# A change to a kernel

A Trainium2 kernel in raw Bass for eight cores. Each change is traced through the code before it is run; then its result is given, and at the end why.

## The inputs

From the reference program:

~~~python
kernel_name = 'mk_seq_postln_d2_jaxref_r8_e6acd0'
~~~

The reference program's inputs, by name, type and shape, before any split over the cores:

~~~text
L0_attn_x: float32 [16, 256, 256]
L0_attn_Wqkv: float32 [768, 256]
L0_attn_Wproj: float32 [256, 256]
L0_ffn_gate_w: float32 [704, 256]
L0_ffn_up_w: float32 [704, 256]
L0_ffn_down_w: float32 [256, 704]
L0_ffn_gate_s: float32 [704]
L0_ffn_up_s: float32 [704]
L0_ffn_down_s: float32 [256]
L1_attn_W_qkv: float32 [8192, 256]
L1_attn_W_z: float32 [4096, 256]
L1_attn_W_a: float32 [32, 256]
L1_attn_W_b: float32 [32, 256]
L1_attn_conv_w: float32 [8192, 1, 4]
L1_attn_A_log: float32 [32]
L1_attn_dt_bias: float32 [32]
L1_attn_norm_w: float32 [128]
L1_attn_W_out: float32 [256, 4096]
L1_ffn_gate_W_packed: int32 [2048, 128]
L1_ffn_gate_scales: float32 [2048, 8]
L1_ffn_up_W_packed: int32 [2048, 128]
L1_ffn_up_scales: float32 [2048, 8]
L1_ffn_down_W_packed: int32 [256, 1024]
L1_ffn_down_scales: float32 [256, 64]
~~~

## The kernel

This version passes the check below. Parts that the changes do not touch are left out, as marked.

~~~python
from contextlib import ExitStack
import concourse.bass as bass
from concourse import mybir
P = 128
F32 = mybir.dt.float32
F32R = mybir.dt.float32r
F16 = mybir.dt.float16
F8 = mybir.dt.float8e4
I32 = mybir.dt.int32
U8 = mybir.dt.uint8
SIGNS = 0x80808080 - (1 << 32)
ALU = mybir.AluOpType
# ... lines 13 to 16 left out
def idle_products(nc, to, weights, columns, n):
    for _ in range(n):
        nc.tensor.matmul(to, weights, columns, start=True, stop=True)
class Norm:
    def __init__(self, ctx, nc, name, tiles, groups=1, strided=False):
        def sb(what, shape):
            return ctx.enter_context(nc.sbuf_tensor(f"{name}_{what}", shape, F32))
        self.tiles, self.groups, self.strided = tiles, groups, strided
# ... lines 25 to 29 left out
        self.s_step, self.s_rstd, self.s_xn, self.s_turned, self.s_high, self.s_low = (ctx.enter_context(nc.semaphore(f"{name}_{n}")) for n in names)
    def tile(self, u, k):
        return k * self.groups + u if self.strided else u * self.tiles + k
    def part(self, columns, u):
        if self.strided:
            return columns.rearrange("p a (k g c) -> p (a k) g c", g=self.groups, c=P)[:, :, u, :]
        n = self.tiles * P
        return columns[:, :, u * n:u * n + n]
    def vector_stats(self, nc, dve, X, u):
        for k in range(self.tiles):
            last = nc.vector.bn_stats(self.stats[:, u, k, :], X[:, self.tile(u, k), :])
        last.then_inc(self.s_step, 1)
    def vector_var(self, nc, dve, u):
        dve.wait_ge(self.s_step, u * 3 + 1)
        for k in range(self.tiles):
            last = nc.vector.bn_aggr(self.mv[:, u, k, :], self.stats[:, u, k, :])
        last.then_inc(self.s_step, 1)
        dve.wait_ge(self.s_step, u * 3 + 2)
        nc.vector.tensor_scalar(self.var[:, u, :], self.mv[:, u, :, 1], LN_EPS, None, ALU.add).then_inc(self.s_step, 1)
    def gpsimd_rstd(self, nc, pool, mhalf, u):
        pool.wait_ge(self.s_step, u * 3 + 3)
        nc.gpsimd.tensor_tensor(self.rstd[:, u, :], self.var[:, u, :], mhalf[:, 0:self.tiles], ALU.pow).then_inc(self.s_rstd, 1)
    def vector_rows(self, nc, dve, X, u):
        dve.wait_ge(self.s_rstd, u + 1)
        for k in range(self.tiles):
            row = X[:, self.tile(u, k), :]
            nc.vector.tensor_scalar(row, row, self.mv[:, u, k, 0:1], self.rstd[:, u, k:k + 1], ALU.subtract, ALU.mult).then_inc(self.s_xn, 1)
    def tensor(self, nc, pe, X, pair, ident, u, odd_even):
        step = self.groups * P if self.strided else P
        for k in range(self.tiles):
            pe.wait_ge(self.s_xn, u * self.tiles + k + 1)
            for kk in range(2):
                cols = slice(kk, 256, 2) if odd_even else slice(kk * P, kk * P + P)
                last = nc.tensor.transpose(pair[:, kk, k * step:k * step + P], X[:, self.tile(u, k), cols], ident[:, :])
        last.then_inc(self.s_turned, 1)
    def scalar(self, nc, act, pair, XH, u, XT=None):
        act.wait_ge(self.s_turned, u + 1)
        if XT is not None:
            nc.scalar.activation(self.part(XT, u), self.turned(pair), ACT.Copy)
        nc.scalar.activation(self.part(XH, u), self.turned(pair), ACT.Copy).then_inc(self.s_high, 1)
    def vector_low(self, nc, dve, pair, XH, XL, u):
        dve.wait_ge(self.s_high, u + 1)
        nc.vector.tensor_tensor(self.part(XL, u), self.turned(pair), self.part(XH, u), ALU.subtract).then_inc(self.s_low, 1)
    def turned(self, pair):
        return self.part(pair, 0) if self.strided else pair
def softmax_attention(nc, c, X, XT, XH, XL, xT, w_qkv, w_proj, NB, constants, later, s_later, packed, values, to_scale):
# ... lines 76 to 78 left out
    with ExitStack() as ctx:
        def sb(name, shape, dt=F32):
            return ctx.enter_context(nc.sbuf_tensor("sa_" + name, shape, dt))
        bank = ctx.enter_context(nc.psum_tensor("sa_banks", [P, 8, 512], F32))
# ... lines 83 to 89 left out
        S = sb("scores", [P, 4, 384])
# ... lines 91 to 96 left out
        norm = Norm(ctx, nc, "sa_norm", 2, groups=2)
# ... lines 98 to 101 left out
        ctx.callback(nc.all_engine_barrier)
        ctx.callback(nc.clear_and_free_semaphores, list(s.values()))
# ... lines 104 to 146 left out
        def _(sp):
            sp.dma_start(w[:, :, 0:512], w_qkv[:, :, 0:512]).then_inc(s["qk_loaded"], 16)
            sp.dma_start(XT[:, :, 0:256], xT[:, :, 0:256]).then_inc(s["qk_loaded"], 16)
# ... lines 150 to 152 left out
            sp.dma_start(XT[:, :, 256:512], xT[:, :, 256:512]).then_inc(s["rest_loaded"], 16)
# ... lines 154 to 183 left out
        def _(pe):
            t = nc.tensor
            def project(b, k, name, at):
                for ct in range(2):
                    for kk in range(2):
                        o = k * 256 + ct * P
                        last = t.matmul(bank[:, at, ct * 256:ct * 256 + 256], w[:, kk, o:o + P], XT[:, kk, b * 256:b * 256 + 256], start=kk == 0, stop=kk == 1)
                last.then_inc(s[name], 1)
# ... lines 192 to 197 left out
            def score(n):
                b, ct, e, pair = heads(n)
                at = banks("score", n)
# ... lines 201 to 222 left out
            def turn(k):
                b, ct = divmod(k, 2)
                at = banks("turn", k)[0]
# ... lines 226 to 232 left out
            def cross(n):
                b, ct, e, pair = heads(n)
                at = banks("weigh", n)
# ... lines 236 to 270 left out
            def out_turn(b):
                at = banks("out_turn", b)[0]
# ... lines 273 to 279 left out
            def out_project(b):
                at = banks("out_project", b)[0]
# ... lines 282 to 287 left out
                last.then_inc(s["projected"], 1)
                if b:
                    pe.wait_ge(s["sums_kept"], UNITS // 2)
                    idle(2)
                    pe.wait_ge(norm.s_step, 3 * b + 1)
                    idle(2)
            def idle(n):
                idle_products(nc, bank[:, SUMS, 0:256], w[:, 0, 0:P], w[:, 1, 0:256], n)
            def turn_rows(b):
                pe.wait_ge(*before("turn_rows", b))
                norm.tensor(nc, pe, X, rows_turned(b), c["ident"], b, False)
# ... lines 299 to 308 left out
        def _(act):
            a = nc.scalar
            a.preload_act_table(ACT.Exp)
            def keep_q(b):
                act.wait_ge(s["q_done"], b + 1)
                for e in range(2):
                    a.activation(qz[:, b, :, e, :], bank[:, SUMS, :].rearrange("p (k t) -> p k t", k=2), ACT.Copy, scale=c["parity"][:, e:e + 1]).then_inc(s["q_kept"], 1)
# ... lines 316 to 320 left out
            def keep_v(b, at):
# ... lines 322 to 324 left out
                a.activation(V[:, b, :, :, 0:16], bank[:, at, :].rearrange("p (k h d) -> p k h d", k=2, d=16), ACT.Copy).then_inc(s["v_kept"], 1)
# ... lines 326 to 335 left out
            def weigh(j):
                if j < UNITS:
# ... lines 338 to 340 left out
                    at = banks("weigh", j)[0]
                    a.activation(ET[:, j % ETS, :, 0:384], bank[:, at:at + 2, 0:384], ACT.Exp, scale=-1.0).then_inc(s["exps"], 1)
                if j % 2 and 3 <= j <= UNITS + 1:
# ... lines 344 to 347 left out
                    a.activation(OT[:, g % 2, :], bank[:, SUMS, 0:256], ACT.Copy).then_inc(s["sums_kept"], 1)
            def out_turn(b):
                act.wait_ge(s["ao_turned"], b + 1)
                if b:
                    act.wait_ge(s["projected"], b)
                a.activation(aoT[:, :, :], bank[:, banks("out_turn", b)[0], :].rearrange("p (k t) -> p k t", k=2), ACT.Copy).then_inc(s["aoT"], 1)
# ... lines 354 to 361 left out
        def _(dve):
            v = nc.vector
            def score(n):
                b, ct, e, pair = heads(n)
                at = banks("score", n)
# ... lines 367 to 395 left out
            def out_project(b):
                if b == 0:
                    dve.wait_ge(s_later, 16 * len(later))
                dve.wait_ge(s["projected"], b + 1)
                rows = X[:, b * 2:b * 2 + 2, :]
                v.tensor_tensor(rows, bank[:, banks("out_project", b)[0], :].rearrange("p (t e) -> p t e", t=2), rows, ALU.add).then_inc(s["res"], 1)
                dve.wait_ge(s["res"], b + 1)
                norm.vector_stats(nc, dve, X, b)
                norm.vector_var(nc, dve, b)
            def turn_rows(b):
                norm.vector_rows(nc, dve, X, b)
            def low_rows(b):
                norm.vector_low(nc, dve, rows_turned(b), XH, XL, b)
# ... lines 409 to 412 left out
            v.memset(c["mhalf"][:, :], -0.5)
# ... lines 414 to 416 left out
            v.tensor_copy(c["ident16"][:, :], c["ident"][:, :])
# ... lines 418 to 424 left out
def gated_ffn(nc, name, c, X, XT, XH, XL, wgu, wd, scaled_by, sizes, func, gate_scale, up_scale, odd_even, out, s_stored, ahead=None, ready=None):
    IT = len(sizes)
    LAG, RING, HRING = 2, 4, 3
    whole_scale = 1.0 if scaled_by is None else Unpack.SCALE
    first_col = [sum(sizes[:i]) for i in range(IT)]
    with ExitStack() as ctx:
        def sb(what, shape, dt=F32):
            return ctx.enter_context(nc.sbuf_tensor(f"{name}_{what}", shape, dt))
        bank = ctx.enter_context(nc.psum_tensor(name + "_banks", [P, 8, 512], F32))
        gact = sb("gate_act", [P, 2, 512])
        h = sb("inter", [P, 2, 512])
# ... lines 436 to 446 stand in the diff
            guw, dnw = sb("gate_up_weights", [P, 2, 4, P]), sb("down_weights", [P, 2, 256])
        def stored(i):
            o, m = first_col[i], sizes[i]
            if scaled_by is None:
                return wgu[:, :, :, o:o + m].rearrange("p a k n -> p (a k) n"), wd[0:m, i, :]
            return wgu[:, :, :, o:o + m], wd[:, i % 2, i // 2 * 256:i // 2 * 256 + 256]
        def whole(i):
            return stored(i) if scaled_by is None else (guw[:, i % 2, :, :], dnw[:, i % 2, :])
        def high_low(i):
            if i < READY:
                return [x[:, i, :].rearrange("p (k n) -> p k n", k=4) for x in ready]
            return wH[:, i % RING, :, :], wL[:, i % RING, :, :]
        def rest_of_weights(engine, nc_engine, i):
# ... lines 460 to 464 left out
            if i >= READY:
                nc_engine.tensor_tensor(wL[:, i % RING, :, 0:m], gu, wH[:, i % RING, :, 0:m], ALU.subtract)
            nc_engine.tensor_tensor(dL[0:m, i % RING, :], dn, dH[0:m, i % RING, :], ALU.subtract).then_inc(s["w_low"], 1)
        @block.gpsimd
        def _(pool):
            g = nc.gpsimd
            for i in range(IT):
                if scaled_by is None:
# ... lines 473 to 482 left out
                    if i >= READY:
                        by = scales[:, 0:2, o:o + P].unsqueeze(2).to_broadcast([P, 2, 2, P])
                        g.tensor_tensor(guw[:, i % 2, :, :].rearrange("p (a k) n -> p a k n", a=2), gu, by, ALU.mult)
                    g.tensor_tensor(dnw[:, i % 2, :], dn, scales[:, 2, i // 2 * 256:i // 2 * 256 + 256], ALU.mult).then_inc(s["w_scaled"], 1)
            if ahead is not None:
# ... lines 488 to 495 stand in the diff
                for k in range(2):
                    sp.wait_ge(norm.s_xn, 2 * k + 2)
                    sp.dma_start(out[:, 2 * k:2 * k + 2, :], X[:, 2 * k:2 * k + 2, :]).then_inc(s_stored, 16)
                sp.wait_ge(s_stored, 32)
        @block.tensor
        def _(pe):
            t = nc.tensor
            def down(i):
# ... lines 504 to 506 left out
                    pe.wait_ge(s["w_low"], i + 1)
                for tt in range(4):
                    for k, (a, b) in enumerate(((hH, dH), (hH, dL), (hL, dH))):
                        last = t.matmul(bank[:, 4 + tt, 0:256], a[0:m, i % HRING, tt * P:tt * P + P], b[0:m, i % RING, :],
                                        start=i == 0 and k == 0, stop=i == IT - 1 and k == 2)
                    if i == IT - 1 and tt % 2:
# ... lines 513 to 520 stand in the diff
                    pe.wait_ge(s["w_high"], i + 1)
                for a, b, what, free in ((0, 0, "gated", "gate_kept"), (1, 2, "upped", "inter")):
                    if i >= 2:
                        pe.wait_ge(s[free], i - 1)
                        if m < P:
                            pe.sem_inc(s["passed"], 1)
                    n = 0
                    for w, x in ((whi, XH), (whi, XL), (wlo, XH)):
                        if w is wlo and i >= READY:
                            pe.wait_ge(s["w_low"], i + 1)
                        for kk in range(2):
                            last = t.matmul(bank[0:m, b + i % 2, :], w[:, 2 * a + kk, 0:m], x[:, kk, :], start=n == 0, stop=n == 5)
                            n += 1
                    last.then_inc(s[what], 1)
                if i >= LAG:
# ... lines 536 to 551 stand in the diff
            def split(i):
                m = sizes[i]
                gu, dn = whole(i)
                if scaled_by is not None:
                    act.wait_ge(s["w_scaled"], i + 1)
                if i >= RING:
                    act.wait_ge(s["down"], i - RING + 1)
                if i >= READY:
                    a.activation(wH[:, i % RING, :, 0:m], gu, ACT.Copy)
                a.activation(dH[0:m, i % RING, :], dn, ACT.Copy).then_inc(s["w_high"], 1)
            def high(i):
# ... lines 563 to 566 left out
                a.activation(hH[0:m, i % HRING, :], h[0:m, i % 2, :], ACT.Copy).then_inc(s["h_high"], 1)
            for i in range(2):
                split(i)
            for i, m in enumerate(sizes):
# ... lines 571 to 573 left out
                scale = whole_scale if gate_scale is None else gate_scale[0:m, i:i + 1]
                a.activation(gact[0:m, i % 2, :], bank[0:m, i % 2, :], func, scale=scale).then_inc(s["gate_kept"], 1)
                if i + 2 < IT:
                    split(i + 2)
                high(i)
                if ahead is not None and i == IT - 2:
# ... lines 580 to 588 stand in the diff
            def low(i):
                m = sizes[i]
                dve.wait_ge(s["h_high"], i + 1)
                if i >= HRING:
                    dve.wait_ge(s["down"], i - HRING + 1)
                v.tensor_tensor(hL[0:m, i % HRING, :], h[0:m, i % 2, :], hH[0:m, i % HRING, :], ALU.subtract).then_inc(s["h_low"], 1)
            if scaled_by is not None:
                for i in range(2):
                    rest_of_weights(dve, v, i)
            for i, m in enumerate(sizes):
# ... lines 599 to 603 left out
                if up_scale is None:
# ... lines 605 to 607 left out
                ins.then_inc(s["inter"], 1)
                if scaled_by is not None and i + 2 < IT:
                    rest_of_weights(dve, v, i + 2)
                low(i)
            for half in range(2):
# ... lines 613 to 626 stand in the diff
    def __init__(self, ctx, nc, packed, values):
        self.nc, self.packed, self.n = nc, packed, len(packed)
        self.words = ctx.enter_context(nc.sbuf_tensor("up_words", [P, self.n, 2048], I32))
        self.bytes = ctx.enter_context(nc.sbuf_tensor("up_bytes", [P, self.n, 512], I32))
        self.part = ctx.enter_context(nc.sbuf_tensor("up_parts", [P, 2, 512], I32))
        self.values = values
        names = ["loaded%d" % k for k in range(self.n)] + "joined parts made".split()
        self.s = {k: ctx.enter_context(nc.semaphore("s_up_" + k)) for k in names}
# ... lines 635 to 640 left out
    def vector(self, dve, i):
        v, s, (k, op) = self.nc.vector, self.s, divmod(i, self.OPS)
        four, a, b = self.bytes[:, k, :], self.part[:, 0, :], self.part[:, 1, :]
# ... lines 644 to 660 left out
K, Q, V0, V1 = range(4)
LEVELS = 7
TURNS = LEVELS - 1
class Decays:
    def __init__(self, ctx, nc, c, XT, w_ab, ab_rows, bank, spare, nbeta, NT, scratch):
        self.nc, self.c, self.XT, self.bank, self.nbeta, self.NT = nc, c, XT, bank, nbeta, NT
        self.tmp = spare[:, 0, 0:4 * NT * 32].rearrange("p (k t h) -> p k t h", k=4, t=NT)
        self.cols = spare[:, 1, 0:NT * 32]
        self.turned = ctx.enter_context(nc.sbuf_tensor("decay_rows", [P, P], F32))
        self.w, self.row = w_ab, ab_rows
        self.scratch, self.s_scratch = scratch
        self.s = {k: ctx.enter_context(nc.semaphore("s_ab_" + k)) for k in ("projected", "scalar", "vector", "cast", "turned", "kept")}
        self.ab = bank[:, 0, 0:NT * 64].rearrange("p (t n) -> p t n", n=64)
        self.first = bank[:, 1:3, :].rearrange("p b (j t) -> p (b j) t", j=2)
    def sync_store(self, sp):
        sp.wait_ge(self.s["kept"], 1)
# ... lines 677 to 688 stand in the diff
            for j in range(2):
                for tt in range(2):
                    column = (2 * b + tt) * 32 + j
                    last = self.nc.tensor.transpose(self.first[:, 2 * b + j, tt * P:tt * P + P], self.cols[:, column:column + 1].to_broadcast([P, P]),
                                                    self.c["ident"][:, :])
        last.then_inc(self.s["cast"], 1)
    def tensor_turn(self, pe):
        self.nc.tensor.transpose(self.bank[:, 3, 0:P], self.cols, self.c["ident"][:, :]).then_inc(self.s["turned"], 1)
# ... lines 697 to 709 left out
    def scalar_decays(self, act):
        act.wait_ge(self.s["vector"], 3)
        self.nc.scalar.activation(self.cols.rearrange("p (t h) -> p t h", t=self.NT), self.tmp[:, 1, :, :], ACT.Exp, scale=-1.0).then_inc(self.s["scalar"], 1)
    def scalar_rows(self, act):
        act.wait_ge(self.s["turned"], 1)
        self.nc.scalar.activation(self.turned[:, :], self.bank[:, 3, 0:P], ACT.Copy).then_inc(self.s["kept"], 1)
    def vector_inputs(self, dve):
        dve.wait_ge(self.s["projected"], 1)
        self.nc.vector.tensor_tensor(self.tmp[:, 0, :, :], self.ab[:, :, 0:32], self.row[:, 0, :].unsqueeze(1).to_broadcast([P, self.NT, 32]),
                                     ALU.add).then_inc(self.s["vector"], 1)
    def vector_logs(self, dve):
# ... lines 721 to 724 left out
        v.tensor_tensor(tmp[:, 1, :, :], tmp[:, 0, :, :], self.row[:, 2, :].unsqueeze(1).to_broadcast([P, self.NT, 32]), ALU.mult).then_inc(s["vector"], 1)
# ... lines 726 to 731 left out
def linear_attention(nc, c, X, XT, XH, XL, scratch, w_in, w_out, taps, first_loads, MP2, moves, NH, NP, next_weights):
    N = NH
    NT = 4 * NP
    COPIES = 96
    with ExitStack() as ctx:
        def sb(name, shape, dt=F32):
            return ctx.enter_context(nc.sbuf_tensor(name, shape, dt))
        def sem(name):
            return ctx.enter_context(nc.semaphore(name))
        bank = ctx.enter_context(nc.psum_tensor("delta_banks", [P, 8, 512], F32))
        nbeta = sb("neg_beta_all", [P, NT, 32])
        w, wH, wL, cw, w_ab, ab_rows = first_loads
# ... lines 744 to 750 left out
        norm = sb("qk_norm", [P, 8])
# ... lines 752 to 770 left out
        oss = sb("o_sumsq", [P, 8])
        fq = sb("q_factor", [P, 2, 2, 2, 2])
        f2 = sb("q_factor2", [P, 2, 8])
        og = sb("o_gain_in", [P, 8])
        ogp = sb("o_gain_pow", [P, 8])
        gain = sb("o_gain", [P, 8])
# ... lines 777 to 793 stand in the diff
        def turned_banks(t):
            k = (PB[K], YB)[t]
            return of_half(bank[:, k:k + 2, :], 0)
        def of_half(x, t):
            return x.rearrange("p j (b t c) -> p (j b) t c", b=2, t=2)[:, :, t, :]
        def next_whole(i):
            return w[:, i, :].rearrange("p (a k n) -> p a k n", a=2, k=2)
        def keys_bank(m, b, part):
            return (YB, WB)[part] if m == 0 and b else PB[K + part]
        def sums_bank(which):
            return bank[:, PB[which], 0:4 * COPIES].rearrange("p (t n) -> p t n", t=4)
        narrow = [slice(k * 64, k * 64 + 64) for k in range(4)]
# ... lines 806 to 823 left out
        def identities(engine, lo, hi):
            blocks_of = Y16[:, lo:hi, :, :].rearrange("p l g (k t) -> p (l g k) t", k=4)
            return engine.tensor_copy(blocks_of, c["ident16"][:, :].unsqueeze(1).to_broadcast([P, (hi - lo) * 8, P]))
        @block.sync
        def _(sp):
            for i in range(NH + 3):
                if 0 < i < NH:
                    if i >= 2:
                        sp.wait_ge(s["kqv_low"], i - 1)
                    sp.dma_start(w[:, :, :], w_in[i][:, :, 0:512]).then_inc(s["kqv_loaded"], 16)
                    if i >= 2:
                        sp.wait_ge(s["conv_done"], (i - 1) * 4)
# ... lines 836 to 839 left out
                if 0 <= h < NH:
                    if h:
                        sp.wait_ge(s["z_low"], h)
                    sp.dma_start(wz[:, :, :], w_in[h][:, :, 512:768]).then_inc(s["z_loaded"], 16)
# ... lines 844 to 855 left out
                if 0 <= h:
                    if h:
                        sp.wait_ge(s["out_low"], h)
                    sp.dma_start(wo[:, :, :], w_out[h]).then_inc(s["out_loaded"], 16)
        @block.gpsimd
        def _(pool):
            g = nc.gpsimd
            def seeds(m):
                if m:
                    pool.wait_ge(s["scanned"], m * 4)
                else:
                    pool.wait_ge(decays.s["vector"], 5)
                g.tensor_copy(nbs[:, :, :].rearrange("p t (b j) -> p t b j", b=2),
                              nbeta[:, :, m * 2:m * 2 + 2].rearrange("p (b t) j -> p t b j", t=2)).then_inc(s["cols"], 1)
                pool.wait_ge(s["cols"], m + 1)
# ... lines 871 to 874 left out
            def kqv_low(m):
                pool.wait_ge(s["kqv_high"], m)
                g.tensor_tensor(wL[:, :, :], w[:, :, :], wH[:, :, :], ALU.subtract).then_inc(s["kqv_low"], 1)
            def z_low(m):
                pool.wait_ge(s["z_high"], m + 1)
                g.tensor_tensor(wzL[:, :, :], wz[:, :, :], wzH[:, :, :], ALU.subtract).then_inc(s["z_low"], 1)
            def square(m, which):
                pool.wait_ge(s["silu_done"], m * 4 + K + which + 1)
                if m:
                    pool.wait_ge(s["ss_done"], m * 2)
                elif which == 0:
                    pool.wait_ge(decays.s["scalar"], 6)
                else:
                    pool.wait_ge(decays.s["turned"], 1)
                g.tensor_tensor(sq[:, which, :], cv[:, K + which, :], cv[:, K + which, :], ALU.mult).then_inc(s["sq_done"], 1)
            def rnorm(m, which):
# ... lines 891 to 894 left out
                g.tensor_tensor(rr[:, o:o + 4], norm[:, o:o + 4], c["mhalf"][:, 0:4], ALU.pow).then_inc(s["rnorm"], 1)
            def wo_low(o):
                pool.wait_ge(s["out_high"], o + 1)
                g.tensor_tensor(woL[:, :, :], wo[:, :, :], woH[:, :, :], ALU.subtract).then_inc(s["out_low"], 1)
            def y_low(o):
                pool.wait_ge(s["y_high"], o + 1)
                g.tensor_tensor(yL[:, :, :], yT[:, :, :], yH[:, :, :], ALU.subtract).then_inc(s["y_low"], 1)
            def gain_pow(o):
                pool.wait_ge(s["gain_in"], o + 1)
                g.tensor_tensor(ogp[:, :], og[:, :], c["mhalf"][:, 0:8], ALU.pow).then_inc(s["gain_pow"], 1)
            def gain_pow_last(t):
                pool.wait_ge(s["gain_in"], N + t)
                cols = slice(4 * t, 4 * t + 4)
                g.tensor_tensor(ogp[:, cols], og[:, cols], c["mhalf"][:, 0:4], ALU.pow).then_inc(s["gain_pow"], 1)
            def next_scaled(i):
                codes, scales, s_scales, n_scales = next_weights
                if i == 0:
                    pool.wait_ge(s_scales, n_scales)
                    pool.wait_ge(s["proj"], N * 4)
                by = scales[:, 0:2, i * P:i * P + P].unsqueeze(2).to_broadcast([P, 2, 2, P])
                g.tensor_tensor(next_whole(i), codes[:, :, :, i * P:i * P + P], by, ALU.mult).then_inc(s["next_scaled"], 1)
# ... lines 916 to 926 left out
            def m16(m):
                pool.wait_ge(s["mp_done"], m * 4 + 3)
                if m:
                    pool.wait_ge(s["y_ready"], m * LEVELS)
                for k in range(2):
# ... lines 932 to 937 stand in the diff
                                ALU.is_ge, 0.0, base=0, channel_multiplier=1)
                identities(g, 3, 5)
                seeds(0)
                square(0, 0)
                square(0, 1)
                rnorm(0, 0)
                identities(g, 5, LEVELS).then_inc(s["filled"], 1)
                rnorm(0, 1)
                m16(0)
                kqv_low(1)
            def step(n):
# ... lines 949 to 956 left out
                later(kqv_low)
                output(wo_low)
                output(y_low)
                ahead(m16)
                now(z_low)
                ahead(rnorm, 1)
            def drain():
# ... lines 964 to 968 left out
                next_scaled(0)
                gain_pow_last(1)
                wo_low(last)
                next_scaled(1)
                for u in range(2):
                    after.gpsimd_rstd(nc, pool, c["mhalf"], u)
            steps(front, step, drain)
        @block.scalar
        def _(act):
            a = nc.scalar
            def scale_out(m, ct):
                act.wait_ge(s["proj"], m * 4 + ct + 1)
# ... lines 981 to 984 left out
                a.activation(cv[:, ct, :], bank[:, PB[ct], :], ACT.Copy, scale=cw[:, m % 2, ct, 3:4]).then_inc(s["conv_scaled"], 1)
            def kqv_high(m):
                act.wait_ge(s["kqv_loaded"], m * 16)
                act.wait_ge(s["proj"], m * 4)
                a.activation(wH[:, :, :], w[:, :, :], ACT.Copy).then_inc(s["kqv_high"], 1)
            def z_high(m):
                act.wait_ge(s["z_loaded"], (m + 1) * 16)
                if m:
                    act.wait_ge(s["z_done"], m * 2)
                a.activation(wzH[:, :, :], wz[:, :, :], ACT.Copy).then_inc(s["z_high"], 1)
            def wo_high(o):
                act.wait_ge(s["out_loaded"], (o + 1) * 16)
                if o:
                    act.wait_ge(s["out_done"], o * 2)
                a.activation(woH[:, :, :], wo[:, :, :], ACT.Copy).then_inc(s["out_high"], 1)
            def y_high(o):
# ... lines 1001 to 1003 left out
                a.activation(yH[:, :, :], yT[:, :, :], ACT.Copy).then_inc(s["y_high"], 1)
            def y_high_last(t):
                act.wait_ge(s["yT_kept"], (N - 1) * 2 + t + 1)
                act.wait_ge(s["out_done"], (N - 1) * 2)
                a.activation(of_half(yH, t), of_half(yT, t), ACT.Copy).then_inc(s["y_high"], 1)
            def next_high(i):
                act.wait_ge(s["next_scaled"], i + 1)
                a.activation(wH[:, i, :], w[:, i, :], ACT.Copy).then_inc(s["next_high"], 1)
            def silu(m, ct):
                act.wait_ge(s["conv_done"], m * 4 + ct + 1)
                a.activation(cv[:, ct, :], cv[:, ct, :], ACT.Silu).then_inc(s["silu_done"], 1)
            def norm_of(m, which):
                act.wait_ge(s["ss_done"], m * 2 + which + 1)
                a.activation(norm[:, 4 * which:4 * which + 4], sums_bank(which)[:, :, 0], ACT.Identity, bias=c["eps6"][:, 0:1]).then_inc(s["norm_done"], 1)
            def keep_v(m, half):
# ... lines 1019 to 1023 left out
                a.activation(VT2[:, m % 2, half, :], bank[:, 6 + half, :], ACT.Copy).then_inc(s["v_kept"], 1)
# ... lines 1025 to 1029 left out
            def keep_o(h, t):
                act.wait_ge(s["o_done"], h * 2 + t + 1)
                b = rows_bank(h, t)
                if h and t == 0:
                    if b == WB:
                        act.wait_ge(s["y_turned"], h * 2)
                    act.wait_ge(s["gain_in"], h)
                if b == WB:
                    a.activation(y[:, t, :], bank[:, b, :], ACT.Copy)
# ... lines 1039 to 1041 left out
            def keep_first(h, again):
                name = "w0b" if again else "w0a"
                act.wait_ge(s[name], h + 1)
                a.activation(W0[:, :], bank[:, WB, :], ACT.Copy).then_inc(s[name + "_kept"], 1)
            def round_v(h):
                act.wait_ge(s["v2_kept"], h + 1)
                a.activation(VR1[:, :], VT2[:, h % 2, 1, :], ACT.Copy).then_inc(s["v2_rounded"], 1)
            def keep_whole(n, lv):
# ... lines 1050 to 1052 left out
                for g in range(2):
                    ins = a.activation(TR[:, g, :], bank[:, XB[g], :], ACT.Copy)
                ins.then_inc(s["t_kept"], 1)
            def keep_x(n, lv):
                act.wait_ge(s["xt_ready"], n * TURNS + lv)
                if lv == 1:
                    a.activation(halves(flat(X16), 1, 1), halves(flat(Y16[:, 0, :, :]), 1, 1), ACT.Copy)
                a.activation(halves(flat(X16), lv, 0), packed(bank[:, XB[0], :], lv), ACT.Copy).then_inc(s["x_kept"], 1)
            def keep_t(n, lv):
                act.wait_ge(s["xt_ready"], n * TURNS + lv)
# ... lines 1063 to 1068 stand in the diff
                scale_out(0, Q)
                decays.scalar_decays(act)
                a.preload_act_table(ACT.Silu)
                silu(0, K)
                scale_out(0, V0)
                silu(0, Q)
                decays.scalar_rows(act)
# ... lines 1076 to 1078 left out
                kqv_high(1)
                silu(0, V0)
                silu(0, V1)
            def step(n):
                later, ahead, now, solving, output = heads_at(n)
                ahead(scale_out, K)
                solving(keep_first, 0)
                ahead(scale_out, Q)
# ... lines 1087 to 1090 left out
                ahead(silu, K)
                now(keep_t, 1)
                ahead(scale_out, V0)
                ahead(silu, Q)
                later(kqv_high)
# ... lines 1096 to 1141 left out
        def _(dve):
            v = nc.vector
            def conv(m, ct, lag):
                raw = bank[:, PB[ct], :].rearrange("p (s t) -> p s t", s=2)
                acc = cv[:, ct, :].rearrange("p (s t) -> p s t", s=2)
                if lag == 1:
                    dve.wait_ge(s["conv_scaled"], m * 4 + ct + 1)
                else:
                    dve.wait_ge(s["conv_step"], m * 8 + ct * 2 + lag - 1)
                v.scalar_tensor_tensor(acc[:, :, lag:256], raw[:, :, 0:256 - lag], cw[:, m % 2, ct, 3 - lag:4 - lag],
                                       acc[:, :, lag:256], ALU.mult, ALU.add).then_inc(s["conv_done" if lag == 3 else "conv_step"], 1)
            def scan(m, k):
                if k == 0:
                    if m:
                        dve.wait_ge(s["spread"], m * 16)
                    else:
                        dve.wait_ge(decays.s["cast"], 1)
# ... lines 1159 to 1162 left out
            def unit_k(m):
                dve.wait_ge(s["rk_cast"], m + 1)
                v.tensor_tensor(kn[:, :], bank[:, PB[K], :], cv[:, K, :], ALU.mult).then_inc(s["k_unit"], 1)
# ... lines 1166 to 1181 left out
            def gain_input_last(t):
                h, cols = N - 1, slice(4 * t, 4 * t + 4)
                dve.wait_ge(s["y_raw"], h * 2 + t + 1)
                v.tensor_tensor(og[:, cols], oss[:, cols], f2[:, h % 2, cols], ALU.mult).then_inc(s["gain_step"], 1)
                dve.wait_ge(s["gain_step"], N + t)
                v.tensor_scalar(og[:, cols], og[:, cols], 1.0 / 128, 1e-6, ALU.mult, ALU.add).then_inc(s["gain_in"], 1)
            def gain_of_last(t):
                cols = slice(4 * t, 4 * t + 4)
                dve.wait_ge(s["gain_pow"], N + t)
                v.tensor_tensor(gain[:, cols], ogp[:, cols], factors(N - 1)[:, cols], ALU.mult).then_inc(s["gain_done"], 1)
# ... lines 1192 to 1210 left out
            def gated_last(t):
# ... lines 1212 to 1214 left out
                dve.wait_ge(s["y_low"], h)
                v.scalar_tensor_tensor(of_half(yT, t), turned_banks(t), c["norm_w"][:, 0:1], of_half(zs[:, h % 2, :, :], t), ALU.mult, ALU.mult).then_inc(s["yT_kept"], 1)
            def y_low_last(t):
                dve.wait_ge(s["y_high"], N + t)
                v.tensor_tensor(of_half(yL, t), of_half(yT, t), of_half(yH, t), ALU.subtract).then_inc(s["y_low"], 1)
# ... lines 1220 to 1223 left out
            def next_low(i):
                dve.wait_ge(s["next_high"], i + 1)
                v.tensor_tensor(wL[:, i, :], w[:, i, :], wH[:, i, :], ALU.subtract)
            def y_low(o):
                dve.wait_ge(s["y_high"], o + 1)
                v.tensor_tensor(yL[:, :, :], yT[:, :, :], yH[:, :, :], ALU.subtract).then_inc(s["y_low"], 1)
            def gated(h, j):
                dve.wait_ge(s["zs_done"], h * 2 + 2)
                dve.wait_ge(s["y_turned"], h * 2 + j + 1)
                if h:
                    dve.wait_ge(s["y_low"], h)
                v.scalar_tensor_tensor(yT[:, j, :], bank[:, 6 + j, :], c["norm_w"][:, 0:1], zs[:, h % 2, j, :], ALU.mult, ALU.mult).then_inc(s["yT_kept"], 1)
            def add_out(h, b):
                dve.wait_ge(s["out_done"], h * 2 + b + 1)
                xs = X[:, 2 * b:2 * b + 2, :]
                v.tensor_tensor(xs, bank[:, 6 + b, :].rearrange("p (t e) -> p t e", t=2), xs, ALU.add).then_inc(s["added"], 1)
            def mask(n, lv):
# ... lines 1241 to 1243 left out
                v.tensor_tensor(Y16[:, lv, :, :].rearrange("p g (b two s) -> p g b two s", two=2, s=1 << lv)[:, :, :, 0, :],
                                bank[:, YB, :].rearrange("p (g b s) -> p g b s", g=2, s=1 << lv),
# ... lines 1246 to 1252 left out
            def residual(h, half):
# ... lines 1254 to 1256 left out
                v.tensor_tensor(RR[:, :], bank[:, WB, :], VT2[:, h % 2, half, :], ALU.add).then_inc(s["r2_kept" if half else "r1_kept"], 1)
            def solved(h, half):
                dve.wait_ge(s["c2" if half else "c1"], h + 1)
                v.tensor_tensor(W[:, half, :], bank[:, WB, :], W0[:, :], ALU.add).then_inc(s["w2_kept" if half else "w1_kept"], 1)
            def carried(h):
                dve.wait_ge(s["v2"], h + 1)
# ... lines 1263 to 1274 stand in the diff
                    conv(0, Q, lag)
                scan(0, 0)
                scan(0, 1)
                unit_k(0)
                scan(0, 2)
# ... lines 1280 to 1286 left out
            def step(n):
# ... lines 1288 to 1292 left out
                ahead(conv, K, 1)
                ahead(conv, K, 2)
                ahead(conv, K, 3)
                ahead(conv, Q, 1)
                solving(residual, 0)
                ahead(conv, Q, 2)
                output(gain_of)
                ahead(conv, Q, 3)
# ... lines 1301 to 1367 left out
        def _(pe):
            t = nc.tensor
            def project(m, ct):
                if ct == K and m:
                    pe.wait_ge(s["kqv_low"], m)
                if ct in (K, Q) and m:
                    pe.wait_ge(s["mp_done"], m * 4)
                elif m:
                    pe.wait_ge(s["v_kept"], m * 2 - (1 if ct == V0 else 0))
                for kk in range(2):
                    for k, (a, b) in enumerate(((wH, XH), (wH, XL), (wL, XH))):
                        ins = t.matmul(bank[:, PB[ct], :], a[:, kk, ct * P:ct * P + P], b[:, kk, :], start=kk == 0 and k == 0, stop=kk == 1 and k == 2)
                ins.then_inc(s["proj"], 1)
            def sums(m, which):
                pe.wait_ge(s["sq_done"], m * 2 + which + 1)
                pe.wait_ge(s["conv_done"], m * 4 + K + which + 1)
# ... lines 1384 to 1392 left out
            def turn_v(m, half):
                pe.wait_ge(s["silu_done"], m * 4 + V1 + 1)
# ... lines 1395 to 1400 left out
            def keys(m, b):
                if b == 0:
                    pe.wait_ge(s["k_unit"], m + 1)
                    pe.wait_ge(s["norm_done"], m * 2 + 2)
                    pe.wait_ge(s["silu_done"], m * 4 + Q + 1)
                elif m:
                    pe.wait_ge(s["mp_done"], m * 4 + 2)
                else:
                    pe.wait_ge(decays.s["kept"], 1)
# ... lines 1410 to 1430 left out
            def out_product(h, b, tiles=(0, 1)):
                if b == 0:
                    pe.wait_ge(s["out_low"], h + 1)
                    pe.wait_ge(s["y_low"], h + 1)
# ... lines 1435 to 1438 left out
            def out_product_last(tt):
                pe.wait_ge(s["out_low"], N)
                pe.wait_ge(s["y_low"], N + tt)
# ... lines 1442 to 1452 left out
            def gate(h, j):
                if j == 0:
                    pe.wait_ge(s["z_low"], h + 1)
                if h + 2 < N:
                    pe.wait_ge(s["conv_done"], (h + 2) * 4 + V0 + j + 1)
# ... lines 1458 to 1460 left out
                for kk in range(2):
                    for k, (a, b) in enumerate(((wzH, XH), (wzH, XL), (wzL, XH))):
                        ins = t.matmul(bank[:, 6 + j, :], a[:, kk, j * P:j * P + P], b[:, kk, :], start=kk == 0 and k == 0, stop=kk == 1 and k == 2)
                ins.then_inc(s["z_done"], 1)
            def level_left(n, lv):
# ... lines 1466 to 1471 left out
                for g in range(2):
                    for k in range(4):
                        xin = c["ident16"][:, :] if lv == 0 else Y16[:, 0, g, blocks[k]] if lv == 1 else X16[:, g, blocks[k]]
                        o = g * 256 + k * 64
                        last = t.matmul(packed(bank[:, YB, o:o + 64], lv), M16[:, g, blocks[k]], halves(xin, lv, 0), start=True, stop=True)
                last.then_inc(s["y_ready"], 1)
            def level_right(n, lv):
# ... lines 1479 to 1483 left out
                for g in range(2):
                    for k in range(4):
                        Y = Y16[:, lv, g, blocks[k]]
                        if lv == LEVELS - 1:
                            last = t.matmul(bank[:, XB[g], blocks[k]], Y, T16[:, g, blocks[k]], start=True, stop=True)
                        else:
                            o = g * 256 + k * 64
                            t.matmul(packed(bank[:, XB[0], o:o + 64], lv), T16[:, g, blocks[k]], halves(Y, lv, 0), start=True, stop=True)
                            last = t.matmul(packed(bank[:, XB[1], o:o + 64], lv), Y, halves(T16[:, g, blocks[k]], lv, 1), start=True, stop=True)
# ... lines 1493 to 1501 stand in the diff
                project(0, V0)
                project(0, V1)
                pe.wait_ge(decays.s["kept"], 1)
                idle(WB, 4)
                sums(0, 0)
                idle(WB, 3)
                sums(0, 1)
                idle(WB, 3)
                rk_cast(0)
                idle(WB, 2)
# ... lines 1512 to 1514 left out
                idle(XB[0], 4)
                pe.wait_ge(s["mp_done"], 3)
                idle(XB[0], 3)
            def products(h, lhs, rhs, done, to=WB):
# ... lines 1519 to 1523 left out
            def matrix(h, part, at):
                return lambda k: MP2[:, h % 3, k, part, at * P:at * P + P]
            def first(h, half):
                if half == 0:
# ... lines 1528 to 1531 left out
                    products(h, inverse(0), VR2[:, h % 2, :], "w0a")
                else:
                    pe.wait_ge(s["v2_rounded"], h + 1)
                    products(h, inverse(1), VR1, "w0b")
# ... lines 1536 to 1545 left out
            def rows_out(h, half):
                to = rows_bank(h, half)
                if half == 0:
                    pe.wait_ge(s["w2_kept" if to == WB else "w1_kept"], h + 1)
# ... lines 1550 to 1631 left out
                    after.tensor(nc, pe, X, after_banks[u], c["ident"], u, True)
                    idle(YB, 5, TR)
            steps(front, step, drain)
def program(nc, a, out, NB=16, NH=16):
    NT = 2 * NB
    with ExitStack() as ctx:
        def sb(name, shape, dt=F32):
            return ctx.enter_context(nc.sbuf_tensor(name, shape, dt))
        X = sb("X", [P, NT, 256])
        XT = sb("XT", [P, 2, NT * P])
        XH, XL = sb("XT_high", [P, 2, NT * P], F32R), sb("XT_low", [P, 2, NT * P], F32R)
# ... lines 1643 to 1646 left out
        s_out = ctx.enter_context(nc.semaphore("s_out"))
        scratch = (nc.dram_tensor("decay_scratch", (NT // 2, 32, 2, P), F32, kind="Internal").ap(), ctx.enter_context(nc.semaphore("s_scratch")))
        s_later = ctx.enter_context(nc.semaphore("s_later"))
# ... lines 1650 to 1655 left out
        with ExitStack() as own:
            def sw(name, shape):
                return own.enter_context(nc.sbuf_tensor(name, shape, F32))
# ... lines 1659 to 1684 left out
def _layout(i):
# ... lines 1686 to 1697 left out
    def cols(s):
# ... lines 1699 to 1722 left out
    after = np.where(r[None] > r[:, None], np.float32(1e30), np.float32(0))
# ... lines 1724 to 1740 left out
~~~

## The check

Each version is built for the chip and then run in the instruction-level simulator with its race detector on. The run must end, and the outputs must be finite and agree with the reference within bounds. A version can fail by a data race, a semaphore race, a deadlock, NaN or inf, wrong values, a read of memory that it has not written, or a refusal by the build. The simulator fills memory that was never written with NaN and refuses most reads of bytes that still belong to an earlier tile.

## Change 1, to the kernel above

~~~diff
--- before.py
+++ after.py
@@ -436,11 +436,10 @@
         hH, hL = sb("inter_high", [P, HRING, 512], F32R), sb("inter_low", [P, HRING, 512], F32R)
         wH, wL = sb("gate_up_high", [P, RING, 4, P], F32R), sb("gate_up_low", [P, RING, 4, P], F32R)
         dH, dL = sb("down_high", [P, RING, 256], F32R), sb("down_low", [P, RING, 256], F32R)
-        norm = Norm(ctx, nc, name + "_norm", 2, groups=2)
+        norm = None if out is None else Norm(ctx, nc, name + "_norm", 2, groups=2)
         names = "w_scaled w_high w_low gated upped gate_kept inter h_high h_low down down_half res passed ahead_high".split()
         s = {k: ctx.enter_context(nc.semaphore(f"{name}_s_{k}")) for k in names}
         block = ctx.enter_context(nc.Block())
-        tail_banks = [bank[:, 2 * u:2 * u + 2, 0:256] for u in range(2)]
         READY = 0 if ready is None else 2
         if scaled_by is not None:
             scales, s_scales, n_scales = scaled_by
@@ -488,8 +487,9 @@
                 whole_w, high_w, low_w = ahead
                 pool.wait_ge(s["ahead_high"], 1)
                 g.tensor_tensor(low_w, whole_w, high_w, ALU.subtract)
-            for u in range(2):
-                norm.gpsimd_rstd(nc, pool, c["mhalf"], u)
+            if norm is not None:
+                for u in range(2):
+                    norm.gpsimd_rstd(nc, pool, c["mhalf"], u)
         @block.sync
         def _(sp):
             if out is not None:
@@ -513,8 +513,6 @@
                         last.then_inc(s["down_half"], 1)
                 if i < IT - 1:
                     last.then_inc(s["down"], 1)
-            def idle(at, n):
-                idle_products(nc, bank[:, at, :], wH[:, 0, 0, :], wH[:, 1, :, :], n)
             for i, m in enumerate(sizes):
                 whi, wlo = high_low(i)
                 if i >= READY:
@@ -536,16 +534,6 @@
                     down(i - LAG)
             for i in range(IT - LAG, IT):
                 down(i)
-            if out is None:
-                idle(2, 6)
-                pe.wait_ge(norm.s_step, 1)
-                idle(2, 4)
-                pe.wait_ge(norm.s_step, 4)
-                idle(2, 4)
-                norm.tensor(nc, pe, X, tail_banks[0], c["ident"], 0, odd_even)
-                idle(2, 2)
-                norm.tensor(nc, pe, X, tail_banks[1], c["ident"], 1, odd_even)
-                idle(4, 9)
         @block.scalar
         def _(act):
             a = nc.scalar
@@ -580,9 +568,6 @@
                     a.activation(ahead[1], ahead[0], ACT.Copy).then_inc(s["ahead_high"], 1)
             if ahead is not None:
                 a.preload_act_table_set("natural_log_exp_and_others")
-            if out is None:
-                for u in range(2):
-                    norm.scalar(nc, act, tail_banks[u], XH, u, XT)
         @block.vector
         def _(dve):
             v = nc.vector
@@ -613,14 +598,13 @@
                 dve.wait_ge(s["down_half"], half + 1)
                 src, rows = bank[:, 4 + 2 * half:6 + 2 * half, 0:256], X[:, 2 * half:2 * half + 2, :]
                 v.scalar_tensor_tensor(rows, src, whole_scale, rows, ALU.mult, ALU.add).then_inc(s["res"], 1)
-                dve.wait_ge(s["res"], half + 1)
-                norm.vector_stats(nc, dve, X, half)
-                norm.vector_var(nc, dve, half)
-            for half in range(2):
-                norm.vector_rows(nc, dve, X, half)
-            if out is None:
+                if norm is not None:
+                    dve.wait_ge(s["res"], half + 1)
+                    norm.vector_stats(nc, dve, X, half)
+                    norm.vector_var(nc, dve, half)
+            if norm is not None:
                 for half in range(2):
-                    norm.vector_low(nc, dve, tail_banks[half], XH, XL, half)
+                    norm.vector_rows(nc, dve, X, half)
 class Unpack:
     SCALE = 64.0
     OPS = 5
@@ -677,12 +661,13 @@
         for tt in range(self.NT):
             sp.dma_start(self.scratch[tt // 2, :, tt % 2, :], self.turned[tt * 32:tt * 32 + 32, :]).then_inc(self.s_scratch, 16)
         sp.wait_ge(self.s_scratch, 16 * self.NT)
-    def tensor_project(self, pe):
-        for tile in range(self.NT):
+    def tensor_project(self, pe, first, end):
+        for tile in range(first, end):
             for kk in range(2):
                 last = self.nc.tensor.matmul(self.bank[:, 0, tile * 64:tile * 64 + 64], self.XT[:, kk, tile * P:tile * P + P],
                                              self.w[:, kk, :], start=kk == 0, stop=kk == 1)
-        last.then_inc(self.s["projected"], 1)
+        if end == self.NT:
+            last.then_inc(self.s["projected"], 1)
     def tensor_cast(self, pe):
         pe.wait_ge(self.s["scalar"], 6)
         for b in range(2):
@@ -777,17 +762,19 @@
         y = sb("y_rows", [P, 2, 512])
         yT = XT
         yH, yL = sb("y_cols_high", [P, 2, 512], F32R), sb("y_cols_low", [P, 2, 512], F32R)
+        YB, XB, WB, PB = 0, (1, 2), 3, (4, 5, 6, 7)
         decays = Decays(ctx, nc, c, XT, w_ab, ab_rows, bank, sq, nbeta, NT, scratch)
+        front_norm = Norm(ctx, nc, "in_norm", 2, groups=2)
+        front_banks = [bank[:, PB[Q + u], :].rearrange("p (a n) -> p a n", a=2) for u in range(2)]
         after = Norm(ctx, nc, "out_norm", 2, groups=2, strided=True)
         after_banks = [bank[:, 2:4, :], bank[:, 4:6, :]]
-        names = ("next_scaled next_high kqv_loaded taps_loaded0 taps_loaded1 z_loaded out_loaded out_high out_low y_high y_low kqv_high kqv_low z_high z_low cols proj conv_scaled conv_step conv_done silu_done "
+        names = ("XT_kept next_scaled next_high kqv_loaded taps_loaded0 taps_loaded1 z_loaded out_loaded out_high out_low y_high y_low kqv_high kqv_low z_high z_low cols proj conv_scaled conv_step conv_done silu_done "
                  "pair spread scanned sq_done ss_done norm_done rnorm rk_cast k_unit filled v_turned v_kept kk_done mp_done m16_done "
                  "seeded minus_i z_done zs_done y_ready y_masked t_first xt_ready x_kept t_kept w0a w0a_kept r1 r1_kept c1 "
                  "w1_kept v2 v2_kept v2_rounded w0b w0b_kept r2 r2_kept c2 w2_kept o_done y_raw o_sq y_scaled gain_step gain_in gain_pow "
                  "gain_done y_turned yT_kept out_done added q_step q_fac").split()
         s = {k: sem("s_" + k) for k in names}
         block = ctx.enter_context(nc.Block())
-        YB, XB, WB, PB = 0, (1, 2), 3, (4, 5, 6, 7)
         blocks = [slice(k * P, k * P + P) for k in range(4)]
         def rows_bank(h, half):
             return XB[half] if h == N - 1 else WB
@@ -932,6 +919,8 @@
                     g.affine_select(M16[:, k, :].rearrange("p (k t) -> p k t", k=4), MP2[:, m % 3, :, 0, k * 256:k * 256 + P], [[0, 4], [1, P]],
                                     ALU.not_equal, 1.0, base=0, channel_multiplier=-1).then_inc(s["m16_done"], 1)
             def front():
+                for u in range(2):
+                    front_norm.gpsimd_rstd(nc, pool, c["mhalf"], u)
                 g.memset(pair[:, :], 1.0).then_inc(s["pair"], 1)
                 pool.wait_ge(s["pair"], 1)
                 g.affine_select(pair[:, :].rearrange("p (b two) -> p b two", two=2), pair[:, :].rearrange("p (b two) -> p b two", two=2), [[-2, 64], [0, 2]],
@@ -1063,6 +1052,10 @@
                 a.activation(halves(flat(T16), lv, 1), packed(bank[:, XB[1], :], lv), ACT.Copy).then_inc(s["t_kept"], 1)
             def front():
                 decays.scalar_row(act)
+                front_norm.scalar(nc, act, front_banks[0], XH, 0, XT)
+                front_norm.scalar(nc, act, front_banks[1], XH, 1)
+                act.wait_ge(front_norm.s_low, 2)
+                a.activation(front_norm.part(XT, 1), front_banks[1], ACT.Copy).then_inc(s["XT_kept"], 1)
                 scale_out(0, K)
                 decays.scalar_exp(act)
                 decays.scalar_log(act)
@@ -1263,12 +1256,20 @@
                 rows = VT2[:, h % 2, 1, :]
                 v.tensor_tensor(rows, bank[:, WB, :], rows, ALU.add).then_inc(s["v2_kept"], 1)
             def front():
+                for u in range(2):
+                    front_norm.vector_stats(nc, dve, X, u)
+                    front_norm.vector_var(nc, dve, u)
+                for u in range(2):
+                    front_norm.vector_rows(nc, dve, X, u)
                 v.memset(seed[:, :, P:2 * P], 0.0)
-                identities(v, 0, 3)
+                for u in range(2):
+                    front_norm.vector_low(nc, dve, front_banks[u], XH, XL, u)
+                identities(v, 0, 2)
                 conv(0, K, 1)
                 conv(0, K, 2)
                 decays.vector_inputs(dve)
                 conv(0, K, 3)
+                identities(v, 2, 3)
                 decays.vector_logs(dve)
                 decays.vector_beta(dve)
                 for lag in (1, 2, 3):
@@ -1493,9 +1494,29 @@
                 last.then_inc(s["xt_ready"], 1)
             def idle(at, n, columns=XH):
                 idle_products(nc, bank[:, at, :], columns[:, 0, 0:P], columns[:, 0, :], n)
+            def project_half(u, rest):
+                pe.wait_ge(front_norm.s_low if rest else front_norm.s_high, u + 1)
+                cols = slice(u * 256, u * 256 + 256)
+                products = [(a, b, kk) for a, b in ((wH, XL),) for kk in range(2)] if rest else [(a, b, kk) for a, b in ((wH, XH), (wL, XH)) for kk in range(2)]
+                for i, (a, b, kk) in enumerate(products):
+                    last = t.matmul(bank[:, PB[K], cols], a[:, kk, 0:P], b[:, kk, cols], start=not rest and u == 0 and i == 0, stop=rest and u == 1 and i == 1)
+                if rest and u:
+                    last.then_inc(s["proj"], 1)
             def front():
-                project(0, K)
-                decays.tensor_project(pe)
+                idle(WB, 6, wH)
+                for u in range(2):
+                    pe.wait_ge(front_norm.s_step, u * 3 + 1)
+                    idle(WB, 4, wH)
+                for u in range(2):
+                    front_norm.tensor(nc, pe, X, front_banks[u], c["ident"], u, False)
+                    idle(WB, 2, wH)
+                project_half(0, False)
+                project_half(1, False)
+                project_half(0, True)
+                decays.tensor_project(pe, 0, NT // 2)
+                project_half(1, True)
+                pe.wait_ge(s["XT_kept"], 1)
+                decays.tensor_project(pe, NT // 2, NT)
                 project(0, Q)
                 decays.tensor_cast(pe)
                 decays.tensor_turn(pe)
~~~

### Trace

1. Hunks in order.
 - `gated_ffn` setup: `norm` becomes None when `out is None`; `tail_banks` is removed.
 - Its Pool block runs `gpsimd_rstd` only with a norm. Its PE block loses `idle` and the tail transposes. Its ACT block loses `norm.scalar`. Its DVE block loses stats, rows and low when `out is None`.
 - `Decays.tensor_project` takes `first, end` and increments `projected` only at `end == NT`.
 - `linear_attention` setup: `YB, XB, WB, PB` move up. `front_norm` (small SBUF, six semaphores), `front_banks` and `XT_kept` are new.
 - Pool front: two rstd calls. ACT front: copies into XH and XT. DVE front: stats, rows and low, with `identities` split. PE front: idles, transposes, `project_half`, and a split `tensor_project`.

2. Removed blocks. Does anything in `gated_ffn` still use a None norm or a lost name? `norm.s_xn` is in the sync block under `if out is not None`. Printed uses of `tail_banks` and `idle` were all in the removed code. Waits on `norm.s_step` left PE together with the increments. The second call has `out` set and keeps stats, rstd, rows and the store. Nothing dangles.

3. The wait on `s["res"]` disappears for the first call, and the next block's DVE reads X with `bn_stats`. What orders this? Before the change, the last DVE instruction of that block wrote XL with `s_low`, no printed line waited on `s_low`, and the next block's PE read XL in `project(0, K)`. So the end of `nc.Block()` already had to order completed engine writes across blocks. Its own code is not printed. X written before the block end is ordered by the same point, and so is Pool's `low_w` (wL) for PE. The dependence is of the same kind as before.

4. Names and shapes. `bank` is created before line 762, and PB now stands before `front_banks`. `Q + u` gives 1 and 2, so the banks are 5 and 6, each viewed [P,2,256]. `Norm.tensor` writes `kk*256 + k*128`, with k and kk in 0..1: columns 0..511, one bank. Operands are F32 X and F32 ident, and the output is F32 in PSUM. `part(XT, 1)` is columns 256:512, [P,2,256], matching the pair. Norm storage is about 160 bytes per partition, too small to sum against an unprinted total.

5. Semaphores of the norm. DVE u=0: stats gives `s_step` 1, aggr 2, add 3. u=1: 4, 5, 6. Pool waits 3, then 6, giving `s_rstd` 1 and 2. DVE rows wait 1, 2 and give `s_xn` 1..4. PE waits 1, 4 on `s_step` for the idles, then `s_xn` 1,2 and 3,4, giving `s_turned` 1, 2. ACT waits 1, 2 and gives `s_high` 1, 2. DVE low waits 1, 2 and gives `s_low` 1, 2. ACT waits `s_low` 2 and gives `XT_kept`. Each count can be reached.

6. Is there a cycle across engines? PE `project_half(0/1, False)` waits `s_high` 1, 2. `project_half(0, True)` waits `s_low` 1, `project_half(1, True)` waits 2, and the last increments `proj` to 1. ACT reaches `scale_out(0, K)` only after `XT_kept`, which needs `s_low` 2, and DVE delivers that before `conv(0, K, 1)`. PE waits `XT_kept` after `proj` is on its way. DVE `vector_inputs` waits `projected`, which PE gives after `XT_kept`. `decays.scalar_row` is first on ACT and its body is left out; it also stood first before. No cycle appears in the printed lines.

7. Bank collisions. Bank 5: PE transposes, then ACT copies XT and XH after `s_turned` 1, then DVE subtracts after `s_high` 1. Meanwhile ACT reads bank 6. Bank 6: ACT reads it for XH, DVE reads after `s_high` 2, and ACT reads again only after `act.wait_ge(front_norm.s_low, 2)`. That wait prevents the ACT and DVE read collision the Trainium skill's PSUM page describes. PE meanwhile writes banks 4, 0 and 3. Next writer of bank 5: `project(0, Q)`, after PE has seen `s_low` 2 and `XT_kept`. Bank 6: `project(0, V0)`, later still. Both are closed.

8. XT for the decays. `tensor_project(pe, 0, 2)` reads XT columns 0:256. ACT wrote them in the instruction before the XH copy that carries `s_high` 1; ScalarE is strict FIFO, so that value covers both. Tiles 2 and 3 read 256:512 after `pe.wait_ge(s["XT_kept"], 1)`. `projected` is incremented once, at `end == NT`. In bank 0 each tile starts and finishes its own 64 columns; a later start clears bits, not data. `yT = XT` is written only in later heads.

9. The accumulation in bank 4. u=0, i=0 has start true: bits of the whole bank clear, columns 0:256 overwritten. i=1..3 add. u=1, first product: start false on columns 256:512. Could it add stale data? The skill's PSUM page says `first_mm` clears the full 2 KiB bank, so these bits are clear and the product overwrites; i=1..3 add. The rest passes add wH·XL to each half with no start. Products in between go to bank 0, so no bit of bank 4 is cleared. Six products per half are wH·XH, wL·XH, wH·XL over kk, equal to `project(0, K)`. Only the last has `stop`, which that page gives as having no effect. Bank 4 is read after `proj` 1, and PE completes in order.

10. The idles with wH write bank 3. `tensor_turn` overwrites columns 0:128 of it later in PE order, and ACT reads them after `turned`. wH comes from the earlier block, and its first replacement, `kqv_high(1)`, waits `proj` 4. Closed.

11. `identities(v, 2, 3)` now follows `conv(0, K, 3)`. Level 2 of Y16 is masked by DVE much later, and PE reads it after mask completion on that in-order queue. The `seed` memset still precedes `vector_beta`, on whose count Pool's `seeds(0)` waits. The rstd calls before `memset(pair)` delay it only.

12. Values. The transposes now use `odd_even` False, where the old call passed an argument from left-out lines. Softmax's `turn_rows`, which feeds an unpacked weight layout, uses False; the DRAM weight layout is unprinted, so this cannot be closed entirely. Rows of X are still normalised in place once.

13. Weighing. No fault was found. The riskiest new access is ACT's second read of bank 6, closed by `act.wait_ge(front_norm.s_low, 2)`, with the start-less first write in bank 4 next. What remains open is the unseen `odd_even` argument and the block end. The forecast is that the version passes.

Verdict before the run: it passes the check (chance of passing: 85 in 100).

### Result

The version passed the check. It also gave the right result on a Trainium2 chip.

## Why change 1 passed

A near version failed with a data race:

~~~text
PsumBankConflict: PSUM bank conflict (core 0): Activation READ(delta_banks) and the earlier DVE READ(delta_banks) both use PSUM bank 5, partitions 0-31, and nothing orders them: the earlier instruction is DVE instruction #219 and engine Activation is only synchronized with DVE instructions through #217.
Prior Instruction I-3679 : DVE TensorTensor wait:S[in_norm_high_kept]>=1 out=[dt.float32r@XT_low_set:[[1024, 128], [512, 2], [1, 256]]] in=[dt.float32@delta_banks_set+2560:[[4096, 128], [1, 512]], dt.float32r@XT_high_set:[[1024, 128], [512, 2], [1, 256]]] op=AluOpType.subtract  update:S[in_norm_low_kept]++1
[cut]
~~~

From that version to this one (the hunks that bear on the fault; 3 others are left out):

~~~diff
--- before.py
+++ after.py
@@ -1052,8 +1053,8 @@
             def front():
                 decays.scalar_row(act)
-                for u in range(2):
-                    front_norm.scalar(nc, act, front_banks[u], XH, u)
-                for u in range(2):
-                    a.activation(front_norm.part(XT, u), front_banks[u], ACT.Copy).then_inc(s["XT_kept"], 1)
+                front_norm.scalar(nc, act, front_banks[0], XH, 0, XT)
+                front_norm.scalar(nc, act, front_banks[1], XH, 1)
+                act.wait_ge(front_norm.s_low, 2)
+                a.activation(front_norm.part(XT, 1), front_banks[1], ACT.Copy).then_inc(s["XT_kept"], 1)
                 scale_out(0, K)
                 decays.scalar_exp(act)
~~~

The easiest place to break is two engines reading one PSUM bank. ACT copies bank 5 or 6 into XH and XT, and DVE subtracts from the same bank. The PSUM page counts read against read as a collision, so this rule comes from both the message and a skill page.

For bank 5, `front_norm.scalar(nc, act, front_banks[0], XH, 0, XT)` issues the XT copy before the XH copy, and only the XH copy carries `s_high`. DVE waits for that count, so both ACT reads are over. For bank 6 the XT copy comes after the subtraction and is held by `act.wait_ge(front_norm.s_low, 2)`.

The near version issued both XH copies and then, with no wait on `s_low`, `a.activation(front_norm.part(XT, u), front_banks[u], ACT.Copy)`. Its message shows I-3679, the DVE subtraction at `delta_banks_set+2560`, which is 5 × 512 and so bank 5, released by `in_norm_high_kept` at 1. The ACT reader is cut off; it is likely the XT copy for u = 0. The same form for u = 1 on bank 6 was exposed too (not run).

The new product order also needs `start=not rest and u == 0 and i == 0`. A second start in bank 4 would clear half 0's bits before its wH·XL products, the first of which would then overwrite its sum (not run).

The trace in hindsight. The forecast was right. Step 7 decided it, with both bank orders closed by the right lines; step 9 closed the accumulation bits. Step 8 has a false aside: "`yT = XT` is written only in later heads". `gated(h, j)` guards its wait with `if h:`, so head 0 writes yT as well; the decay projections come in the PE front, and the calls of `gated` are left out. Steps 3, 11 and 12 rested on unseen code: the block end, the body of `vector_beta`, and the old `odd_even` argument with the weight layout. The pass in the simulator and the right result on the chip settle the doubt about False in the transposes for this version, and found no fault at the block end.

To carry over. When a second ACT copy is taken from a PSUM bank that DVE also reads, check that it either precedes the copy whose semaphore releases DVE or waits, directly or through another engine, for DVE's completion count. When two column halves of one bank are accumulated interleaved on the same partitions, check that no product after the first one issued there has start.
